# A change to a kernel

A Trainium2 kernel in raw Bass. Each change is traced through the code before it is run; then its result is given, and at the end why.

## The inputs

From the reference program:

~~~python
kernel_name = 'mk_vit_tower_cls_d2_tok_img1024_r4_85823e'
~~~

The reference program's inputs, by name, type and shape:

~~~text
x: float32 [8, 256, 64, 2]
cls_tok: float32 [1, 1, 256]
L0_tok_log_dt: float32 [256]
L0_tok_inv_A_real: float32 [256, 64]
L0_tok_A_imag: float32 [256, 64]
L0_tok_B_ri: float32 [256, 64, 2]
L0_attn_W_qkv: float32 [256, 768]
L0_attn_b_qkv: float32 [768]
L0_attn_W_proj: float32 [256, 256]
L0_attn_b_proj: float32 [256]
L0_ffn_Wr: float32 [256, 8]
L0_ffn_W1: float32 [8, 256, 384]
L0_ffn_W2: float32 [8, 384, 256]
L0_ffn_W3: float32 [8, 256, 384]
L1_attn_in_proj_w: float32 [768, 256]
L1_attn_in_proj_b: float32 [768]
L1_attn_out_proj_w: float32 [256, 256]
L1_attn_out_proj_b: float32 [256]
L1_attn_Qp_w: float32 [64, 256]
L1_attn_Qp_b: float32 [64]
L1_attn_Kp_w: float32 [64, 256]
L1_attn_Kp_b: float32 [64]
L1_attn_Vp_w: float32 [256, 256]
L1_attn_Vp_b: float32 [256]
L1_attn_lam: float32 []
L1_attn_ff1_w: float32 [1024, 256]
L1_attn_ff1_b: float32 [1024]
L1_attn_ff2_w: float32 [256, 1024]
L1_attn_ff2_b: float32 [256]
L1_attn_ln1_g: float32 [256]
L1_attn_ln1_b: float32 [256]
L1_attn_ln2_g: float32 [256]
L1_attn_ln2_b: float32 [256]
L1_ffn_w_gate: float32 [704, 256]
L1_ffn_w_up: float32 [704, 256]
L1_ffn_w_down: float32 [256, 704]
~~~

## The kernel

This version passes the check below. Parts that the changes do not touch are left out, as marked.

~~~python
import math
from contextlib import ExitStack
import concourse.bass as bass
from concourse import mybir
ALU = mybir.AluOpType
ACT = mybir.ActivationFunctionType
AX = mybir.AxisListType
F32 = mybir.dt.float32
I32 = mybir.dt.int32
ds = bass.ds
P = 128
BATCH = 8
# ... lines 13 to 23 left out
        self.base, self.before, self.n = 0, 0, 0
    def begin(self):
        self.before, self.n = self.base + self.n, 0
# ... lines 27 to 98 left out
    ps = pb("tk_ps", [P, 8, 512])
# ... lines 100 to 379 left out
def banded_attention(nc, mem, w, loads, sem, sb, pb):
# ... lines 381 to 391 left out
    S = sb("ba_s", [P, 2, 2, TOK])
# ... lines 393 to 397 left out
    pt = sb("ba_pt", [P, 2, 2 * P])
# ... lines 399 to 404 left out
    ps = pb("ba_ps", [P, 8, 512])
    XB, QB, KB, VB, CB, YB = 0, 1, 3, 5, 6, 7
    names = ("xn_ready", "x_ps", "xt_ready", "xc_ready", "q_ps", "k_ps", "qk_sb", "v_ps", "v_sb", "s_ps",
             "s_sb", "max_ready", "e_ready", "pt_ps", "pt_sb", "o_ps", "on_ready", "ot_ps", "ot_sb", "y_ps", "y_free",
# ... lines 409 to 413 left out
    with nc.Block() as block:
# ... lines 415 to 448 left out
        def _(act):
# ... lines 450 to 466 left out
            def body(u, p, first, more):
                act.wait_ge(z["s_ps"], u + 1)
# ... lines 469 to 472 left out
                act.wait_ge(z["max_ready"], u + 1)
                for t in range(2):
                    nc.scalar.activation(E[:, p, t, :], S[:, p, t, :], ACT.Exp, bias=nm[:, p, t:t + 1],
                                         accum_out=sums[:, p, t:t + 1]).then_inc(z["e_ready"], 1)
                act.wait_ge(z["pt_ps"], u + 1)
                nc.scalar.activation(pt[:, :, :], ps[:, KB, :].rearrange("p (c q) -> p c q", c=2), ACT.Copy
# ... lines 479 to 499 left out
        def _(dve):
# ... lines 501 to 503 left out
            normalise(nc, mem, CLS, xnc[:, :]).then_inc(z["xn_ready"], 1)
            def front(u):
                normalise(nc, mem, 2 * u, xn[:, 0, :])
                normalise(nc, mem, 2 * u + 1, xn[:, 1, :]).then_inc(z["xn_ready"], 1)
# ... lines 508 to 513 left out
            def body(u, p, first, more):
# ... lines 515 to 519 left out
                nc.vector.tensor_reduce(nm[:, p, :], S[:, p], AX.X, ALU.max, negate=True
                                        ).then_inc(z["max_ready"], 1)
                if more:
                    values(u + 1)
                dve.wait_ge(z["e_ready"], 2 * u + 2)
# ... lines 525 to 569 left out
        def _(pe):
            pe.wait_ge(z["xn_ready"], 1)
# ... lines 572 to 575 left out
            def front(u, p, first):
                pe.wait_ge(z["xn_ready"], u + 2)
# ... lines 578 to 601 left out
            def body(u, p, first, more):
# ... lines 603 to 608 left out
                last.then_inc(z["s_ps"], 1)
# ... lines 610 to 615 left out
                pe.wait_ge(z["e_ready"], 2 * u + 2)
# ... lines 617 to 620 left out
                last.then_inc(z["pt_ps"], 1)
                pe.wait_ge(z["pt_sb"], u + 1)
                for t in range(2):
                    for c in range(2):
                        last = nc.tensor.matmul(ps[:, VB, t * SEQ:(t + 1) * SEQ], pt[:, c, t * P:(t + 1) * P],
# ... lines 626 to 679 left out
def experts(nc, mem, w, loads, sem, sb, pb):
# ... lines 681 to 707 left out
    sl = sb("ex_sl", [P, 2, WID])
# ... lines 709 to 712 left out
    ps = pb("ex_ps", [P, 8, 512])
    XB, LB = 0, 1
    HB, GB, CB, YB = 0, 2, 4, 5
    names = ("xn_ready", "x_ps", "xs_ready", "xt_ready", "lg_ps", "lg_free", "vst", "pst", "norm_ready",
# ... lines 717 to 722 left out
    with nc.Block() as block:
# ... lines 724 to 843 left out
        def _(dve):
# ... lines 845 to 855 left out
            normalise(nc, mem, 1, xn[:, 1, :]).then_inc(z["xn_ready"], 1)
            def take_high(u):
                high_part(nc.vector, xm[:, :, :], xs[:, :, :]).then_inc(z["xm_ready"], 1)
            with dve.Fori(1, BATCH) as u:
                dve.wait_ge(z["x_ps"], u)
                normalise(nc, mem, 2 * u, xn[:, 0, :])
                normalise(nc, mem, 2 * u + 1, xn[:, 1, :]).then_inc(z["xn_ready"], 1)
# ... lines 863 to 865 left out
            normalise(nc, mem, CLS, xn[:, 0, :]).then_inc(z["xn_ready"], 1)
# ... lines 867 to 965 left out
        def _(pe):
# ... lines 967 to 974 left out
            with pe.Fori(0, BATCH) as u:
                pe.wait_ge(z["xn_ready"], u + 1)
# ... lines 977 to 988 left out
            pe.wait_ge(z["xn_ready"], BATCH + 1)
# ... lines 990 to 1033 left out
                for m in range(KC):
                    cols = slice(j * SEQ + m * P, j * SEQ + (m + 1) * P)
                    last = split_product(nc, ps[:, YB + m, 0:WID], [t[:, p, 2, cols] for t in wsp],
                                         [t[:, i % 3, :] for t in ghl], start=(j == 0), stop=(j == NJ - 1))
                last.then_inc(z["down_ps"], 1)
            def turn_sums(u):
                pe.wait_ge(z["acc_done"], (NE - 1) * BATCH + u + 1)
                if u:
                    pe.wait_ge(z["t_done"], u)
                for t in range(2):
                    for m in range(KC):
                        last = nc.tensor.transpose(ps[:, 7, t * SEQ + m * P:t * SEQ + (m + 1) * P],
                                                   acc[:, u, m, 1 + t * P:1 + (t + 1) * P], ident[:, :])
                last.then_inc(z["t_ps"], 1)
            def body(e, p, first, more):
                for i in range(UNITS):
                    if i + 1 < UNITS:
                        up(e, p, i + 1, first)
                    elif more:
                        up(e + 1, 1 - p, 0, False)
                    down(e, p, i, first)
                    if not more and i % NJ == 0 and i // NJ >= 3:
                        turn_sums(i // NJ - 3)
            up(0, 0, 0, True)
            pipelined(pe, NE, body)
            for u in range(BATCH - 3, BATCH):
                turn_sums(u)
            pe.wait_ge(z["ym_ready"], NE * BATCH)
            for k in range(KC):
                last = nc.tensor.transpose(ps[0:BATCH, YB, k * P:(k + 1) * P], acc[:, :, k, 0], ident[:, :])
            last.then_inc(z["t_ps"], 1)
def fused_attention(nc, mem, w, loads, sem, sb, pb):
    ident, zt = mem["ident"], mem["z"]
    NH, DH, R, KEEP, FILL = 16, 16, 64, 51, 5
    SLOTS = NH + 1
    NC4 = 4
    ROUNDS = -(-KEEP // 8)
    LAST = KEEP - 8 * (ROUNDS - 1)
    W5 = TOK + FILL
    xn = sb("fa_xn", [P, 2, SEQ])
    xnc = sb("fa_xnc", [P, SEQ])
    xTc = sb("fa_xTc", [P, KC, BATCH])
    xT = sb("fa_xT", [P, KC, TOK])
    wqk, bqk = w["qk"], w["bqk"]
    qT = sb("fa_qT", [P, 2, NC4, TOK])
    kT = sb("fa_kT", [P, 2, NC4, TOK])
    kall = sb("fa_kall", [P, BATCH, NC4, TOK])
    qc = sb("fa_qc", [P, NC4, BATCH])
    q2 = sb("fa_q2", [R, TOK])
    q2c = sb("fa_q2c", [R, BATCH])
    k2 = sb("fa_k2", [R, BATCH, TOK])
    v = sb("fa_v", [P, BATCH, 2, 2 * SEQ])
    vc = sb("fa_vc", [P, BATCH, 2 * SEQ])
    E = sb("fa_e", [P, 2, 2, TOK])
    e0 = sb("fa_e0", [P, 2, 2, NH])
    E2 = sb("fa_e2", [P, 2, W5])
    WK = sb("fa_wk", [P, 2, 2, W5])
    top = sb("fa_top", [P, 8])
    rep = sb("fa_rep", [P, 8])
    nm = sb("fa_nm", [P, 2, 2])
    sums = sb("fa_sums", [P, 2, SLOTS, 2])
    kept = sb("fa_kept", [P, 2])
    r2 = sb("fa_r2", [P, 2, 2])
    rs = sb("fa_rs", [P, NH, 2])
    pt = sb("fa_pt", [P, 2, 2, 2 * P])
    cx = sb("fa_cx", [P, 2, SEQ])
    sp_ = sb("fa_sp", [P, 2, SEQ])
    cT = sb("fa_cT", [P, KC, 2 * P])
    sg = sb("fa_sg", [P, 2])
    sbo = sb("fa_sbo", [P, SEQ])
    hm = sb("fa_hm", [P, NC4, NH])
    dm = sb("fa_dm", [P, KC, NH])
    QM = [t[:, :, :, :].rearrange("p a c t -> p (a c t)")[:, 0:2 * BATCH * BATCH * NH].rearrange(
        "p (c b e h) -> p c b e h", c=2, b=BATCH, e=BATCH) for t in (qT, kT)]
    q2m = sb("fa_q2m", [R, BATCH, BATCH])
    ptf = pt[:, :, :, :].rearrange("p a c q -> p (a c q)")
    ptc = ptf[:, 0:3 * P].rearrange("p (c r) -> p c r", c=3)
    pt2c = ptf[:, 3 * P:3 * P + 3 * BATCH].rearrange("p (c b) -> p c b", c=3)
    cc = cx[:, :, :].rearrange("p t n -> p (t n)")[:, 0:KC * BATCH * NH].rearrange(
        "p (m b h) -> p m b h", m=KC, b=BATCH)
# ... lines 1114 to 1120 stand in the diff
             "ptc_ps", "ptc_sb", "oc_ps", "oc_ready", "yc_ps", "dve_go", "pool_go")
    z = {n: sem("fa_" + n) for n in names}
    def image(t, u):
        return t[:, u] if isinstance(u, int) else t[:, ds(u, 1)]
    def f_before(u, s, first=False, more=True):
        finished = sum(f < s for f in FINISH_SLOTS)
        if isinstance(u, int) and u == BATCH:
            return 14 + 14 + 17 * (BATCH - 2) + 3 + finished
        if not more:
            return 17 * u + 11 + finished
        if first:
            return 14 + s - finished
        return 17 * u + 11 + s
    FINISH_SLOTS = (2, 4, 6)
    FRONT = {0: "x", 1: "q0", 3: "q1", 5: "q2", 7: "q3", 8: "k0", 9: "k1", 10: "k2", 11: "v0", 12: "k3",
             13: "v1", 14: "Q", 15: "v2", 16: "K"}
    LATE = (3, 7)
    INITIAL = {name: i for i, name in enumerate(FRONT.values())}
    ROUNDS_AT = {1: (0,), 4: (1,), 5: (2,), 6: (3,), 7: (4,), 8: (5, 6), 9: (7,), 11: (8,), 12: (9, 10),
                 13: (11,), 14: (12, 13)}
    KEPT_AT = {10: 0, 16: 1}
    with nc.Block() as block:
        @block.sync
        def _(sp):
            for dst, src in loads:
                sp.dma_start(dst, src).then_inc(z["fetched"], 16)
            sp.wait_ge(z["fetched"], 16 * len(loads))
        @block.gpsimd
        def _(pool):
            clear_spent(pool, mem)
            s = Steps(pool, z["pst"])
            g = nc.gpsimd
            def step(ins):
                s(ins)
                s.wait()
            reciprocal_deviation(nc, pool, mem, s)
            pool.sem_inc(z["norm_ready"], 1)
            step(g.tensor_scalar(bqk[:, 0:NC4], bqk[:, 0:NC4], 0.25, None, ALU.mult))
            step(g.tensor_scalar(w["bq2"][:, 0:1], w["bq2"][:, 0:1], 0.125, None, ALU.mult))
            pool.sem_inc(z["w_ready"], 1)
            pool.wait_ge(z["sig_ready"], 1)
            step(g.tensor_scalar(sbo[:, :], w["bo"][:, :], sg[:, 0:1], None, ALU.mult))
            pool.sem_inc(z["sbo_ready"], 1)
            def base(u):
                pool.wait_ge(z["xn_ready"], u + 2)
                g.tensor_tensor(zt[:, ds(2 * u, 2), :], xn[:, :, :], bc(sbo[:, :], 1, 2), ALU.add
                                ).then_inc(z["zb_ready"], 1)
            def class_column(u):
                pool.sem_inc(z["pool_go"], 1)
                g.tensor_copy(xT[:, :, 0:1], xTc[:, :, ds(u, 1)]).then_inc(z["xc_ready"], 1)
            def keys(u, p, idx):
                pool.wait_ge(z["f_free"], idx)
                pool.sem_inc(z["pool_go"], 1)
                g.tensor_copy(kall[:, ds(u, 1), :, :], kT[:, p, :, :]).then_inc(z["kall_done"], 1)
            def sparse_sum(u):
                pool.wait_ge(z["sp_ready"], u + 1)
                g.tensor_tensor(zt[:, ds(2 * u, 2), :], zt[:, ds(2 * u, 2), :], sp_[:, :, :], ALU.add
                                ).then_inc(z["zs_done"], 1)
            def body(u, p, first, more):
                for sl in range(SLOTS):
                    if sl == 1 and more:
                        base(u + 1)
                        pool.wait_ge(z["f_free"], f_before(u, 1, first, more))
                        class_column(u + 1)
                    if sl == 5 and not first:
                        sparse_sum(u - 1)
                    if sl == 13 and more:
                        keys(u + 1, 1 - p, f_before(u, 13, first, more))
                    if sl:
                        pool.wait_ge(z["e_ready"], u * SLOTS + sl + 1)
                        if sl == 1 and not first:
                            pool.wait_ge(z["ctx_done"], u)
                        pool.sem_inc(z["pool_go"], 1)
                        g.tensor_copy(e0[:, p, :, sl - 1], E[:, (p + sl) % 2, :, 0]).then_inc(z["e0_done"], 1)
            base(0)
            pool.wait_ge(z["xct_sb"], 1)
            class_column(0)
            keys(0, 0, INITIAL["k3"] + 1)
            step(g.memset(hm[:, :, :], 1.0))
            step(g.affine_select(out=hm[:, :, :], in_=hm[:, :, :], compare_op=ALU.is_ge, fill=0.0, base=0,
# ... lines 1201 to 1205 left out
                                 pattern=[[128, KC], [-16, NH]], channel_multiplier=1))
            step(g.affine_select(out=dm[:, :, :], in_=dm[:, :, :], compare_op=ALU.is_ge, fill=0.0, base=15,
                                 pattern=[[-128, KC], [16, NH]], channel_multiplier=-1))
            step(g.memset(zt[:, CLS, :], 0.0))
            step(g.tensor_tensor(zt[0:BATCH, CLS, :], xnc[0:BATCH, :], sbo[0:BATCH, :], ALU.add))
            pipelined(pool, BATCH, body)
            sparse_sum(BATCH - 1)
            pool.wait_ge(z["e_ready"], BATCH * SLOTS)
            for j in range(2):
                step(g.memset(QM[j], 0.0))
                for b in range(BATCH):
                    step(g.tensor_tensor(QM[j][:, :, b, b, :], bc(qc[:, 2 * j:2 * j + 2, b], 2, NH),
                                         hm[:, 2 * j:2 * j + 2, :], ALU.mult))
            step(g.tensor_tensor(q2m[:, :, :], bc(q2c[:, :], 2, BATCH), mem["eye8"][0:R, :, :], ALU.mult))
            pool.sem_inc(z["qm_ready"], 1)
        @block.scalar
        def _(act):
            cp = nc.scalar.activation
            act.wait_ge(z["norm_ready"], 1)
            cp(sg[:, 1:2], w["lam"][:, :], ACT.Exp, scale=-1.0).then_inc(z["ast"], 1)
            act.wait_ge(z["xct_ps"], 1)
            cp(xTc[:, :, :], ps[:, CB, 0:KC * BATCH].rearrange("p (k b) -> p k b", k=KC), ACT.Copy
               ).then_inc(z["xct_sb"], 1)
            act.wait_ge(z["w_ready"], 1)
            def take_front(u, p, name, before):
                if name[0] == "v":
                    return
                act.wait_ge(z["f_ps"], before + 1)
                src = ps[:, FB, 0:TOK]
                if name == "x":
                    cp(xT[:, :, 1:TOK], ps[:, FB, :].rearrange("p (k t) -> p k t", k=KC), ACT.Copy
                       ).then_inc(z["f_free"], 1)
                elif name[0] == "q":
                    c = int(name[1])
                    cp(qc[:, c, ds(u, 1)], src[:, 0:1], ACT.Identity, bias=bqk[:, c:c + 1], scale=0.25)
                    cp(qT[:, p, c, :], src, ACT.Identity, bias=bqk[:, c:c + 1], scale=0.25
                       ).then_inc(z["f_free"], 1)
                elif name[0] == "k":
                    c = int(name[1])
                    cp(kT[:, p, c, :], src, ACT.Identity, bias=bqk[:, NC4 + c:NC4 + c + 1]
                       ).then_inc(z["f_free"], 1)
                elif name == "Q":
                    cp(q2c[:, ds(u, 1)], src[0:R, 0:1], ACT.Identity, bias=w["bq2"][:, 0:1], scale=0.125)
                    cp(q2[:, :], src[0:R], ACT.Identity, bias=w["bq2"][:, 0:1], scale=0.125
                       ).then_inc(z["f_free"], 1)
                else:
                    cp(k2[:, ds(u, 1), :], src[0:R], ACT.Identity, bias=w["bq2"][:, 1:2]
                       ).then_inc(z["f_free"], 1)
            def turned_context(before):
                act.wait_ge(z["f_ps"], before + 1)
                cp(cT[:, :, :], ps[:, FB, :].rearrange("p (m t) -> p m t", m=KC), ACT.Copy
                   ).then_inc(z["f_free"], 1)
            def take_probs(u, sl, p):
                act.wait_ge(z["pt_ps"], u * SLOTS + sl - 1)
                cp(pt[:, (p + sl) % 2], ps[:, PB + (p + sl) % 2, :].rearrange("p (c q) -> p c q", c=2), ACT.Copy
                   ).then_inc(z["pt_act"], 1)
            def body(u, p, first, more):
                for sl in range(SLOTS):
                    b = f_before(u, sl, first, more)
                    if more and sl in FRONT:
                        if sl == 8 and not first:
                            act.wait_ge(z["kall_done"], u)
                        take_front(u + 1, 1 - p, FRONT[sl], b)
                    if sl == 4 and not first:
                        turned_context(b)
                    n = u * SLOTS + sl
                    act.wait_ge(z["max_ready"], n + 1)
                    par = (p + sl) % 2
                    if sl == 0:
                        if not first:
                            act.wait_ge(z["wk_ready"], u)
                    else:
                        if sl >= 3:
                            act.wait_ge(z["pt_ps"], n - 2)
                            act.wait_ge(z["e0_done"], u * NH + sl - 2)
                        elif not first:
                            act.wait_ge(z["pt_ps"], n - 2 if sl == 2 else n - 2)
                            act.wait_ge(z["e0_done"], u * NH)
                    for t in range(2):
                        dst = E2[:, t, 0:TOK] if sl == 0 else E[:, par, t, :]
# ... lines 1286 to 1297 stand in the diff
               ).then_inc(z["ec_ready"], 1)
            cp(E2[0:BATCH, 0, 0:TOK], ps[0:BATCH, SB + 1, 0:TOK], ACT.Exp, bias=nm[0:BATCH, 0, 1:2],
               accum_out=sums[0:BATCH, 0, 0, 1:2]).then_inc(z["ec_ready"], 1)
            act.wait_ge(z["ptc_ps"], 1)
            cp(ptc[:, 0:2, :], ps[:, PB, 0:2 * P].rearrange("p (c r) -> p c r", c=2), ACT.Copy
               ).then_inc(z["ptc_sb"], 1)
            cp(ptc[0:1, 2, :], ps[0:1, PB, 2 * P:3 * P], ACT.Copy).then_inc(z["ptc_sb"], 1)
            act.wait_ge(z["ptc_ps"], 2)
            cp(pt2c[:, 0:2, :], ps[:, PB + 1, 0:2 * BATCH].rearrange("p (c r) -> p c r", c=2), ACT.Copy
               ).then_inc(z["ptc_sb"], 1)
            cp(pt2c[0:1, 2, :], ps[0:1, PB + 1, 2 * BATCH:3 * BATCH], ACT.Copy).then_inc(z["ptc_sb"], 1)
        @block.vector
        def _(dve):
            tt, ts, stt = nc.vector.tensor_tensor, nc.vector.tensor_scalar, nc.vector.scalar_tensor_tensor
            s = Steps(dve, z["vst"], 0)
            s(nc.vector.memset(rep[:, LAST:8], -1.0))
            s(nc.vector.memset(E2[:, :, TOK:W5], -1.0))
            dve.wait_ge(z["ast"], 1)
            s(ts(sg[:, 0:1], sg[:, 1:2], 1.0, None, ALU.add))
            s.wait()
            s(nc.vector.reciprocal(sg[:, 0:1], sg[:, 0:1]))
            s.wait()
            s(ts(sg[:, 1:2], sg[:, 0:1], -1.0, 1.0, ALU.mult, ALU.add))
            s.wait()
            dve.sem_inc(z["sig_ready"], 1)
            dve.wait_ge(z["norm_ready"], 1)
            normalise(nc, mem, CLS, xnc[:, :]).then_inc(z["xn_ready"], 1)
            def front(u):
                if not isinstance(u, int):
                    dve.wait_ge(z["zb_ready"], u)
                elif u:
                    dve.wait_ge(z["zb_ready"], u)
                normalise(nc, mem, 2 * u, xn[:, 0, :])
                normalise(nc, mem, 2 * u + 1, xn[:, 1, :]).then_inc(z["xn_ready"], 1)
            def values(u, t, before):
                dve.wait_ge(z["f_ps"], before + 1)
                dst = v[:, ds(u, 1), t, :] if t < 2 else vc[:, ds(u, 1), :]
                tt(dst, ps[:, FB, :], w["bv"][:, :], ALU.add).then_inc(z["f_free"], 1)
            def keep_round(r, src, dst, tp, rp):
                dve.sem_inc(z["dve_go"], 1)
                s(nc.vector.max(out=tp, in_=src if r == 0 else dst))
                s.wait()
                if r == ROUNDS - 1:
                    s(nc.vector.tensor_copy(rp[:, 0:LAST], tp[:, 0:LAST]))
                    s.wait()
                    tp = rp
                dve.sem_inc(z["dve_go"], 1)
                s(nc.vector.match_replace(out=dst, in_to_replace=tp, in_values=src if r == 0 else dst,
                                          imm_value=-2.0))
                s.wait()
            def kept_weights(src, dst, total, keptv, rv, om):
                s(stt(dst, dst, -1.5, src, ALU.is_lt, ALU.mult))
                s.wait()
                s(nc.vector.tensor_reduce(keptv, dst, AX.X, ALU.add))
                s.wait()
                s(stt(keptv, total, 1e-9, keptv, ALU.mult, ALU.add))
                s.wait()
                s(nc.vector.reciprocal(keptv, keptv))
                s.wait()
# ... lines 1357 to 1362 stand in the diff
                dve.wait_ge(z["ctx_ps"], u + 1)
                dve.wait_ge(z["e0_done"], NH * (u + 1))
                heads = [cx[:, t, :].rearrange("p (h d) -> p h d", h=NH) for t in range(2)]
                row = image(vc, u)
                row = (row if isinstance(u, int) else row.rearrange("p a n -> p (a n)"))[:, 0:SEQ]
                row = row.rearrange("p (h d) -> p h d", h=NH)
                for t in range(2):
                    s(tt(heads[t], row, bc(e0[:, p, t, :], 2, DH), ALU.mult))
                s.wait()
                s(tt(cx[:, :, :], cx[:, :, :], ps[:, CB, :].rearrange("p (t n) -> p t n", t=2), ALU.add))
                s.wait()
                dve.sem_inc(z["ctx_done"], 1)
            def scale_context(u, p):
                heads = [cx[:, t, :].rearrange("p (h d) -> p h d", h=NH) for t in range(2)]
                for t in range(2):
                    s(tt(heads[t], heads[t], bc(rs[:, :, t], 2, DH), ALU.mult))
                s.wait()
                dve.sem_inc(z["cx_ready"], 1)
            def sparse(u, p, before):
                dve.wait_ge(z["f_ps"], before + 1)
                for t in range(2):
                    s(stt(sp_[:, t, :], vc[:, ds(u, 1), SEQ:2 * SEQ], WK[:, p, t, 0:1],
                          ps[:, FB, t * SEQ:(t + 1) * SEQ], ALU.mult, ALU.add))
                s.wait()
                dve.sem_inc(z["f_free"], 1)
            def scale_sparse(u, p):
                for t in range(2):
                    s(ts(sp_[:, t, :], sp_[:, t, :], r2[:, p, t:t + 1], None, ALU.mult))
                s.wait()
                dve.sem_inc(z["sp_ready"], 1)
            def add_dense(u, before):
                dve.wait_ge(z["f_ps"], before + 1)
                dve.wait_ge(z["zs_done"], u + 1)
                s(tt(zt[:, ds(2 * u, 2), :], zt[:, ds(2 * u, 2), :],
                     ps[:, FB, :].rearrange("p (t d) -> p t d", t=2), ALU.add))
                s.wait()
                dve.sem_inc(z["f_free"], 1)
            def statistics(u):
# ... lines 1401 to 1410 stand in the diff
                s.per = FINISH + ROUND_STEPS
                s.unit(u)
                if not first:
                    s.base = s.base - FINISH
                for sl in range(SLOTS):
                    b = f_before(u, sl, first, more)
                    n = u * SLOTS + sl
                    if sl == 0 and more:
                        front(u + 1)
                    if not first and sl == 3:
                        sparse(u - 1, 1 - p, f_before(u, 2, first, more))
                    if not first and sl == 7:
                        add_dense(u - 1, f_before(u, 6, first, more))
                    dve.wait_ge(z["s_ps"], n + 1)
# ... lines 1425 to 1432 stand in the diff
                        if sl == 2:
                            context(u - 1, 1 - p)
                        if sl == 3:
                            scale_context(u - 1, 1 - p)
                        if sl == 4:
                            scale_sparse(u - 1, 1 - p)
                        if sl == 9:
                            statistics(u - 1)
                    if sl == 1:
                        dve.wait_ge(z["e_ready"], u * SLOTS + 1)
                    for t, r in (divmod(r, ROUNDS) for r in ROUNDS_AT.get(sl, ())):
                        keep_round(r, E2[:, t, :], WK[:, p, t, :], top[:, :], rep[:, :])
                    if sl in KEPT_AT:
                        t = KEPT_AT[sl]
                        kept_weights(E2[:, t, 0:TOK], WK[:, p, t, 0:TOK], sums[:, p, 0, t:t + 1], kept[:, t:t + 1],
                                     r2[:, p, t:t + 1], sg[:, 1:2])
                        if t:
                            dve.sem_inc(z["wk_ready"], 1)
                if first:
                    assert s.n == ROUND_STEPS, (s.n, ROUND_STEPS)
                else:
                    s.end()
            front(0)
            for t in range(3):
                values(0, t, INITIAL["v" + str(t)])
            s.begin()
# ... lines 1459 to 1465 stand in the diff
            scale_sparse(BATCH - 1, 1)
            add_dense(BATCH - 1, f_before(BATCH, 6))
            statistics(BATCH - 1)
            B8 = slice(0, BATCH)
            dve.wait_ge(z["sc_ps"], 1)
            s(nc.vector.tensor_reduce(nm[:, 0, 0:1], ps[:, SB, 0:TOK], AX.X, ALU.max, negate=True))
            dve.wait_ge(z["s2c_ps"], 1)
            s(nc.vector.tensor_reduce(nm[B8, 0, 1:2], ps[B8, SB + 1, 0:TOK], AX.X, ALU.max, negate=True))
            s.wait()
            dve.sem_inc(z["mc_ready"], 1)
            dve.wait_ge(z["ec_ready"], 1)
            s(nc.vector.reciprocal(rs[:, 0, 0:1], sums[:, 0, 0, 0:1]))
            s.wait()
            s(ts(E[:, 0, 0, :], E[:, 0, 0, :], rs[:, 0, 0:1], None, ALU.mult))
            s.wait()
            dve.sem_inc(z["pc_ready"], 1)
            dve.wait_ge(z["ec_ready"], 2)
            for r in range(ROUNDS):
                keep_round(r, E2[B8, 0, :], WK[B8, 0, 0, :], top[B8, :], rep[B8, :])
            kept_weights(E2[B8, 0, 0:TOK], WK[B8, 0, 0, 0:TOK], sums[B8, 0, 0, 1:2], kept[B8, 0:1], r2[B8, 0, 0:1],
                         sg[B8, 1:2])
            s(ts(WK[B8, 0, 0, 0:TOK], WK[B8, 0, 0, 0:TOK], r2[B8, 0, 0:1], None, ALU.mult))
            s.wait()
            dve.sem_inc(z["p2c_ready"], 1)
            dve.wait_ge(z["oc_ps"], 1)
            for b in range(BATCH):
                s(tt(cc[:, :, b, :], ps[:, SB + 2, 0:KC * BATCH * NH].rearrange(
                    "p (m b h) -> p m b h", m=KC, b=BATCH)[:, :, b, :], dm[:, :, :], ALU.mult))
            s.wait()
            s(nc.vector.tensor_reduce(oc[:, 0], cc, AX.X, ALU.add))
            s.wait()
            s(ts(oc[:, 0], oc[:, 0], sg[:, 0:1], None, ALU.mult))
            s(nc.vector.tensor_copy(oc[:, 1], ps[:, SB + 3, 0:KC * BATCH].rearrange("p (m b) -> p m b", m=KC)))
            s.wait()
            dve.sem_inc(z["oc_ready"], 1)
            dve.wait_ge(z["yc_ps"], 1)
            for j in range(2):
                s(tt(zt[B8, CLS, :], zt[B8, CLS, :], ps[B8, CB + j, 0:SEQ], ALU.add))
                s.wait()
            s(nc.vector.bn_stats(mem["bn"][:, CLS, :], zt[:, CLS, :]))
            s.wait()
            aggregate(nc, mem)
        @block.tensor
        def _(pe):
            mm = nc.tensor.matmul
            pe.wait_ge(z["xn_ready"], 1)
            for k in range(KC):
                last = nc.tensor.transpose(ps[:, CB, k * BATCH:(k + 1) * BATCH], xnc[0:BATCH, k * P:(k + 1) * P],
                                           ident[0:BATCH, 0:BATCH])
            last.then_inc(z["xct_ps"], 1)
            def front_step(u, name, before):
                if not isinstance(before, int) or before:
                    pe.wait_ge(z["f_free"], before)
                if name == "x":
                    pe.wait_ge(z["xn_ready"], u + 2)
                    for k in range(KC):
                        for t in range(2):
                            last = nc.tensor.transpose(ps[:, FB, k * 2 * P + t * P:k * 2 * P + (t + 1) * P],
                                                       xn[:, t, k * P:(k + 1) * P], ident[:, :])
                elif name[0] in "qkQK":
                    if name == "q0":
                        pe.wait_ge(z["xc_ready"], u + 1)
                        pe.wait_ge(z["w_ready"], 1)
                    for k in range(KC):
                        if name[0] in "qk":
                            c = int(name[1]) + (NC4 if name[0] == "k" else 0)
                            lhs = wqk[:, k, c * P:(c + 1) * P]
                        else:
                            lhs = w["qk2"][:, k, (R if name == "K" else 0):(R if name == "K" else 0) + R]
                        last = mm(ps[0:lhs.shape[1], FB, 0:TOK], lhs, xT[:, k, :], start=(k == 0),
                                  stop=(k == KC - 1))
                else:
                    t = int(name[1])
                    for k in range(KC):
                        lhs = xT[:, k, 1 + t * P:1 + (t + 1) * P] if t < 2 else xT[:, k, 0:1].broadcast_to([P, P])
                        last = mm(ps[:, FB, :], lhs, w["v"][:, k, :], start=(k == 0), stop=(k == KC - 1))
                last.then_inc(z["f_ps"], 1)
            def scores(u, sl, p, first):
                par = (p + sl) % 2
                n = u * SLOTS + sl
                if sl == 0:
                    pe.wait_ge(z["f_free"], f_before(u, 0, first, True))
                if sl >= 2 or not first:
                    pe.wait_ge(z["e_ready"], n - 1)
                for t in range(2):
                    cols = slice(1 + t * P, 1 + (t + 1) * P)
                    if sl == 0:
                        last = mm(ps[:, SB + 2 * par + t, 0:TOK], q2[:, cols],
                                  k2[:, u] if isinstance(u, int) else k2[:, ds(u, 1), :], start=True, stop=True)
                    else:
                        c, j = divmod(sl - 1, 4)
                        rows = slice(32 * j, 32 * j + DH)
                        last = mm(ps[:, SB + 2 * par + t, 0:TOK], qT[rows, p, c, cols], kT[rows, p, c, :],
# ... lines 1559 to 1570 stand in the diff
                if sl == 1:
                    pe.wait_ge(z["wk_ready"], u)
                else:
                    pe.wait_ge(z["e_ready"], n)
                if not (isinstance(u, int) and u == 0 and sl < 4):
                    probs_taken(u, sl - 2)
                for c in range(2):
                    for t in range(2):
                        cols = slice(1 + c * P, 1 + (c + 1) * P)
                        src = WK[:, 1 - p, t, cols] if sl == 1 else E[:, 1 - par, t, cols]
                        last = nc.tensor.transpose(ps[:, PB + par, (c * 2 + t) * P:(c * 2 + t + 1) * P], src,
                                                   ident[:, :])
                last.then_inc(z["pt_ps"], 1)
            def weighted(u, sl, p, before=None):
                par = (p + sl - 1) % 2
                n = u * SLOTS + sl
                probs_taken(u, sl - 1)
                if sl == 2:
                    pe.wait_ge(z["f_free"], before)
                if sl == 3 and not (isinstance(u, int) and u == 0):
                    pe.wait_ge(z["ctx_done"], u)
                img, hd = (u - 1, sl + 14) if sl < 3 else (u, sl - 3)
                for t in range(2):
                    for c in range(2):
                        cols = slice(SEQ, 2 * SEQ) if sl == 2 else slice(hd * DH, (hd + 1) * DH)
                        rhs = v[:, img, c, cols] if isinstance(img, int) else v[:, ds(img, 1), c, cols]
                        dst = (ps[:, FB, t * SEQ:(t + 1) * SEQ] if sl == 2 else
                               ps[:, CB, t * SEQ + hd * DH:t * SEQ + (hd + 1) * DH])
                        last = mm(dst, pt[:, par, c, t * P:(t + 1) * P], rhs, start=(c == 0), stop=(c == 1))
                if sl == 2:
                    last.then_inc(z["f_ps"], 1)
                elif sl == 1:
                    last.then_inc(z["ctx_ps"], 1)
            def turn_context(u, before):
                pe.wait_ge(z["cx_ready"], u + 1)
                pe.wait_ge(z["f_free"], before)
                for m in range(KC):
                    for t in range(2):
                        last = nc.tensor.transpose(ps[:, FB, (m * 2 + t) * P:(m * 2 + t + 1) * P],
                                                   cx[:, t, m * P:(m + 1) * P], ident[:, :])
                last.then_inc(z["f_ps"], 1)
            def project(before):
                pe.wait_ge(z["f_free"], before)
                for t in range(2):
                    for m in range(KC):
                        last = mm(ps[:, FB, t * SEQ:(t + 1) * SEQ], cT[:, m, t * P:(t + 1) * P], w["o"][:, m, :],
                                  start=(m == 0), stop=(m == KC - 1))
                last.then_inc(z["f_ps"], 1)
            def body(u, p, first, more):
                for sl in range(SLOTS):
                    b = f_before(u, sl, first, more)
                    scores(u, sl, p, first)
                    if more and sl in FRONT and sl not in LATE:
                        front_step(u + 1, FRONT[sl], b)
                    if not first or sl >= 2:
                        turn_probs(u, sl, p)
                    if not first or sl >= 3:
                        weighted(u, sl, p, b)
                    if more and sl in LATE:
                        front_step(u + 1, FRONT[sl], b)
                    if not first and sl == 4:
                        turn_context(u - 1, b)
                    if not first and sl == 6:
                        project(b)
            for i, name in enumerate(FRONT.values()):
                front_step(0, name, i)
            pipelined(pe, BATCH, body)
            turn_probs(BATCH, 0, 0)
            weighted(BATCH, 0, 0)
            turn_probs(BATCH, 1, 0)
            weighted(BATCH, 1, 0)
            weighted(BATCH, 2, 0, f_before(BATCH, 2))
            turn_context(BATCH - 1, f_before(BATCH, 4))
            project(f_before(BATCH, 6))
            pe.wait_ge(z["qm_ready"], 1)
            pe.wait_ge(z["kall_done"], BATCH)
            pe.wait_ge(z["e_ready"], BATCH * SLOTS)
            for b in range(BATCH):
                for c in range(NC4):
                    last = mm(ps[:, SB, 0:TOK], QM[c // 2][:, c % 2, b].rearrange("p b h -> p (b h)"), kall[:, b, c, :],
# ... lines 1651 to 1656 left out
            for rows, src, bank, name in ((P, E[:, 0, 0, :], PB, "pc_ready"),
                                          (BATCH, WK[0:BATCH, 0, 0, :], PB + 1, "p2c_ready")):
# ... lines 1659 to 1694 left out
    ps = pb("ff_ps", [P, 8, 512])
# ... lines 1696 to 1900 left out
    sl = sb("qf_sl", [P, HI])
# ... lines 1902 to 1908 left out
    ps = pb("qf_ps", [P, 8, 512])
# ... lines 1910 to 2243 left out
~~~

## The check

Each version is built for the chip and then run in the instruction-level simulator with its race detector on. The run must end, and the outputs must be finite and agree with the reference within bounds. A version can fail by a data race, a semaphore race, a deadlock, NaN or inf, wrong values, a read of memory that it has not written, or a refusal by the build. The simulator fills memory that was never written with NaN and refuses most reads of bytes that still belong to an earlier tile. The race detector takes semaphore waits and drains, with what follows from them, as order. Queue order serves between TensorE's matmuls and transposes, except in the row-tile case below; on another engine it does not order a compute instruction's write after an earlier compute instruction's read, whatever the distance. It also counts as data races, when nothing orders them, two engines on one PSUM bank and 32-partition quadrant, reads included; two matmuls from different row tiles of one tiling mode into one bank and quadrant; and two Pool instructions in which different Q7 cores both read or both write the same 16 partitions, the cores being counted from each operand's start partition. A wait on an engine's compute instruction covers its earlier compute instructions. Most reads of SBUF or PSUM bytes last written under another tensor's name are refused, padding included.

## Change 1, to the kernel above

~~~diff
--- before.py
+++ after.py
@@ -1114,7 +1114,7 @@
     oc = sb("fa_oc", [P, 2, KC, BATCH])
     ps = pb("fa_ps", [P, 8, 512])
     SB, PB, CB, FB = 0, 4, 6, 7
-    names = ("xn_ready", "zb_ready", "s_ps", "max_ready", "e_ready", "e0_done", "pt_ps", "pt_act", "pt_dve", "ctx_ps",
+    names = ("xn_ready", "zb_ready", "s_ps", "max_ready", "e_ready", "e0_done", "pt_ps", "pt_act", "ctx_ps",
              "ctx_done", "f_ps", "f_free", "cx_ready", "sp_ready", "zs_done", "vst", "pst", "ast", "norm_ready",
              "xct_ps", "xct_sb", "xc_ready", "kall_done", "fetched", "w_ready", "sig_ready", "sbo_ready",
              "rounds", "wk_ready", "qm_ready", "sc_ps", "s2c_ps", "mc_ready", "ec_ready", "pc_ready", "p2c_ready",
@@ -1286,12 +1286,13 @@
                         last = cp(dst, ps[:, SB + 2 * par + t, 0:TOK], ACT.Exp, bias=nm[:, par, t:t + 1],
                                   accum_out=sums[:, p, sl, t:t + 1])
                     last.then_inc(z["e_ready"], 1)
-                    if sl % 2 == 0 and not (first and sl < 2):
+                    if not (first and sl < 2):
                         take_probs(u, sl, p)
             for i, name in enumerate(FRONT.values()):
                 take_front(0, 0, name, i)
             pipelined(act, BATCH, body)
             take_probs(BATCH, 0, 0)
+            take_probs(BATCH, 1, 0)
             turned_context(f_before(BATCH, 4))
             act.wait_ge(z["mc_ready"], 1)
             cp(E[:, 0, 0, :], ps[:, SB, 0:TOK], ACT.Exp, bias=nm[:, 0, 0:1], accum_out=sums[:, 0, 0, 0:1]
@@ -1357,6 +1358,7 @@
                 s(ts(rv, keptv, om, None, ALU.mult))
                 s.wait()
             def context(u, p):
+                dve.wait_ge(z["e_ready"], (u + 1) * SLOTS)
                 s(nc.vector.reciprocal(rs[:, :, :], sums[:, p, 1:SLOTS, :]))
                 s.wait()
                 s(ts(rs[:, :, :], rs[:, :, :], sg[:, 0:1], None, ALU.mult))
@@ -1401,10 +1403,6 @@
                 for t in range(2):
                     s(nc.vector.bn_stats(mem["bn"][:, ds(2 * u + t, 1), :], zt[:, ds(2 * u + t, 1), :]))
                 s.wait()
-            def take_probs(u, sl, p):
-                dve.wait_ge(z["pt_ps"], u * SLOTS + sl - 1)
-                nc.vector.tensor_copy(pt[:, (p + sl) % 2], ps[:, PB + (p + sl) % 2, :].rearrange(
-                    "p (c q) -> p c q", c=2)).then_inc(z["pt_dve"], 1)
             FINISH = 14
             ROUND_STEPS = 2 * (2 * ROUNDS + 1) + 10
             def body(u, p, first, more):
@@ -1425,8 +1423,6 @@
                     par = (p + sl) % 2
                     nc.vector.tensor_reduce(nm[:, par, :], ps[:, SB + 2 * par:SB + 2 * par + 2, 0:TOK], AX.X,
                                             ALU.max, negate=True).then_inc(z["max_ready"], 1)
-                    if sl % 2 == 1 and not (first and sl < 2):
-                        take_probs(u, sl, p)
                     if more and FRONT.get(sl, "")[:1] == "v":
                         values(u + 1, int(FRONT[sl][1]), b)
                     if not first:
@@ -1459,7 +1455,6 @@
             pipelined(dve, BATCH, body)
             s.after(BATCH)
             s.base -= FINISH
-            take_probs(BATCH, 1, 0)
             context(BATCH - 1, 1)
             scale_context(BATCH - 1, 1)
             sparse(BATCH - 1, 1, f_before(BATCH, 2))
@@ -1559,12 +1554,7 @@
                                   start=True, stop=True)
                 last.then_inc(z["s_ps"], 1)
             def probs_taken(u, sl):
-                if sl < 0:
-                    u, sl = u - 1, sl + SLOTS
-                if sl % 2 == 0:
-                    pe.wait_ge(z["pt_act"], (SLOTS + 1) // 2 * u + sl // 2)
-                else:
-                    pe.wait_ge(z["pt_dve"], SLOTS // 2 * u + (sl - 1) // 2)
+                pe.wait_ge(z["pt_act"], SLOTS * u + sl - 1)
             def turn_probs(u, sl, p):
                 par = (p + sl) % 2
                 n = u * SLOTS + sl
~~~

### Trace

1. The hunks in order.
 - The names list loses `"pt_dve"`.
 - ACT body: the guard drops `sl % 2 == 0`, so odd slots are copied too (PSUM banks 4 and 5 into `pt`, `pt_act`).
 - ACT tail: `take_probs(BATCH, 1, 0)` is added.
 - DVE `context`: gains `dve.wait_ge(z["e_ready"], (u + 1) * SLOTS)`.
 - DVE `take_probs`, its call in the body and its tail call are removed, and with them the waits `pt_ps >= u * SLOTS + sl - 1`.
 - PE `probs_taken` becomes one wait, `pt_act >= SLOTS * u + sl - 1`.

2. Names. `z` is built from `names`, so any remaining `z["pt_dve"]` would fail. The printed lines that used it are all in the diff. The PE tail lines 1651-1656 and 1659 onward are left out and cannot be checked.

3. Count of `pt_act`. Image 0 takes slots 2 to 16, 15 copies. Images 1 to 7 take 17 each, 119, so 134. The tail adds two, giving 136. After copy (u, sl) the count is 17u + sl - 1: (0,2) gives 1, (1,0) gives 16, (7,16) gives 134, (8,1) gives 136. That is the new formula, and one engine makes every increment in order.

4. Each use of `probs_taken`.
 - `turn_probs(0,4)` asks for (0,2), value 1, the last user of that bank. Slots below 4 of image 0 are skipped, and their banks are fresh.
 - `turn_probs(u,0)` passes sl = -2: 17u - 3, which is copy (u-1,15): 17(u-1) + 14 = 17u - 3. The removed `sl < 0` branch is not needed, because 17 slots run on linearly.
 - `turn_probs(u,1)` passes -1: 17u - 2, copy (u-1,16).
 - `weighted(u,0)` also passes -1, the copy just before it.
 - `weighted(8,2)` passes 1: 136, which the added tail call supplies.
 Int times a loop value already occurred as `(SLOTS + 1) // 2 * u`. The thresholds meet the counts.

5. Does `take_probs` wait for the right transpose? `pt_ps` after `turn_probs(u,sl)` is also 17u + sl - 1, the first being (0,2) at 1. The tail asks for 135 and 136, raised by `turn_probs(8,0)` and `(8,1)`. Bank parity is `PB + (p + sl) % 2` on both sides.

6. Overwriting `pt`. Copy (u,sl) writes the half read by `weighted(u, sl-1)`, which read copy sl-2. PE issues that `weighted` before `turn_probs(u,sl)`, whose last transpose carries the increment. The Trainium skill's tensor-engine page says matmuls start and complete in program order, so the `pt_ps` wait covers the read. Two ACT writes to one half are separated by the same chain.

7. Can ACT now block on something that needs a later ACT step? At the end of slot sl ACT waits for `turn_probs(u,sl)`. That needs `scores(u,sl)` (`e_ready` n - 1), `e_ready` n from the preceding slot, copy sl - 2, and any early front step with its `f_free` count. ACT's front copy precedes its exp, so all are earlier on ACT. In slot 1 the transpose waits for `wk_ready` u, for which ACT already waited in slot 0.

8. Slots where PE does late work before ACT may continue. Slot 3: ACT begins with `q1`, which PE issues after `weighted(u,3)`. That needs copy 2 (end of ACT slot 2) and `ctx_done` u. `context(u-1)` in DVE slot 2 needs `e_ready` 17u, `ctx_ps` u from `weighted(u,1)` (copy 0), and `e0_done` 16u; all exist.
 Slot 4: `turned_context` waits for `turn_context`, after `weighted(u,4)`, which needs copy 3. ACT makes copy 3 at the end of slot 3, and its wait on `turn_probs(u,3)` precedes `weighted(u,3)` on PE, so nothing circles.
 Slot 7: `q3` follows `weighted(u,7)` and copy 6, and the `f_free` from `add_dense`, which follows `project` in slot 6 and Pool's `sparse_sum`. No cycle is found.

9. What did the removed DVE waits protect? First `sums`: `context` reads `sums[:, p, 1:SLOTS]`, whose slot 16 entry ACT writes last. The new wait gives 17u inside body u and 136 in the tail, exactly the end of that image's exps, and 136 is the total. So that read is ordered.

10. Next `nm[:, par, :]`, overwritten by DVE every second slot. `s_ps` n + 1 comes from `scores`, which waited for `e_ready` n - 1, the exp of slot n - 2. ACT's bias read is therefore finished.
 `WK[:, p]`, rewritten two images later from slot 1: PE reads it in `turn_probs(u+1,1)`, before `scores(u+1,2)`, whose `s_ps` DVE waits for.
 `E2`: DVE rounds keep their own wait, `u * SLOTS + 1`, at slot 1.
 `xn`, overwritten by `front(u+1)` in slot 0: from image 1 on, PE's reads were one image earlier, before many `s_ps` increments, and in image 0 they precede the `f_ps` counts that `values(0, t, ...)` waited for; Pool's are covered by `zb_ready`.
 `cx`: PE's transposes of the former image precede later scores. `sp_`: Pool's read is covered by `zs_done`.

11. Did PE rely on `pt_dve` for DVE's results or reads? `v` is guarded by `f_free`, with `scores` slot 0 waiting `f_before(u,0)`. `CB` is guarded by `ctx_done` at slot 3, `FB` by `f_free`, `WK` by `wk_ready`, `cx` by `cx_ready`. The score banks are freed by `e_ready`, which follows `max_ready`. Nothing printed loses its guard.

12. DVE step counts. The removed copies incremented `pt_dve`, not `vst`, so `FINISH = 14` and `ROUND_STEPS` are unaffected. The new wait is no step.

13. Operands and banks. The ACT copy from PSUM to `pt` is the form already used on even slots. Banks 4 and 5 are now touched only by PE and ACT, ordered by `pt_ps` and `pt_act`. In the tail, PE's class transposes into them follow `weighted(8,2)`, which waited for 136. ACT's `ptc` writes follow `ptc_ps`, after all reads of `pt`.

14. Weighing. The riskiest accesses are DVE's read of slot 16's `sums`, closed by the new `e_ready` wait, and the odd-slot copies in ACT's queue, where steps 7 and 8 find no cycle. The remaining doubt is the unprinted tail lines. The forecast is that the version passes.

Verdict before the run: it passes the check (chance of passing: 93 in 100).

### Result

The version passed the check.

## Why change 1 passed

A near version failed with a data race:

~~~text
RaceCondition: Single-core race (core 0)
READ(fa_sums) without proper synchronization with prior op WRITE(fa_sums) which is Activation instruction #1166, but this READ is only synchronized with Activation instructions through #1165.
Prior Instruction I-8625 : ACT Activation wait:S[fa_e0_done]>=125 out=[dt.float32@fa_e_set:[[1028, 128], [1, 257]], dt.float32@fa_sums_set+64:[[68, 128], [1, 1]]] in=[dt.float32@fa_ps_set:[[4096, 128], [1, 257]], dt.float32@fa_nm_set:[[4, 128], [1, 1]], 1, 0] func=ActivationFunctionType.Exp 
Current Instruction I-9859 : DVE Reciprocal out=[dt.float32@fa_rs_set:[[32, 128], [1, 32]]] in=[dt.float32@fa_sums_set+36:[[68, 128], [1, 32]]]  update:S[fa_vst]++1
~~~

From that version to this one:

~~~diff
--- before.py
+++ after.py
@@ -1359,4 +1359,5 @@
                 s.wait()
             def context(u, p):
+                dve.wait_ge(z["e_ready"], (u + 1) * SLOTS)
                 s(nc.vector.reciprocal(rs[:, :, :], sums[:, p, 1:SLOTS, :]))
                 s.wait()
~~~

The change could most easily have broken at the reciprocal in `context(BATCH - 1, 1)`, which reads `sums[:, p, 1:SLOTS, :]` before any `ctx_ps` or `e0_done` wait.

In the passing kernel the tail call `take_probs(BATCH, 1, 0)` on DVE waited for `pt_ps` at 8 * 17 + 1 - 1 = 136. The transposes behind that count had waited for `e_ready` 136, so every exp was done. The change removes that call, and `dve.wait_ge(z["e_ready"], (u + 1) * SLOTS)`, 136 for u = 7, replaces its protection.

The near version lacks that one line. DVE's last related wait is then `s_ps` 136, from `scores(7, 16)`, which waited for `e_ready` only at n - 1 = 134, the exps through slot 14. The message agrees: the write is at offset 64 = 34 + 2 * 15, which is half 1, slot 15, t = 0, and its `e0_done` wait is 7 * 16 + 15 - 2 = 125. The read starts at 36 = 34 + 2, slot 1.

Inside the loop the line adds nothing needed: DVE's slot-1 wait `u * SLOTS + 1` already covers the preceding image.

The rule comes from the message: a read must be ordered after the activation that wrote the bytes. The near run shows this race; the full version's pass shows the line closes it.

On a chip. No chip run of this version is shown, and a pass in the simulator leaves that open.

The trace in hindsight. The forecast was right. Step 9 decided it: it asked what the removed DVE waits protected, named `sums`, and closed it with the new wait, 136 in the tail. It did not separate the tail, where the wait is essential, from the loop bodies, where DVE was already covered. 

The `pt_act` recount holds: 15 + 119 + 2 = 136, and the linear formula meets each copy. Steps 2 and 13 rested partly on the left-out PE tail lines. For those runs in the simulator the pass settles a remaining `pt_dve` use, a deadlock around the odd-slot copies, and the class-tail bank accesses.

To carry over. When a copy is moved off an engine, list what its removed semaphore wait also covered for that engine's later reads, and check the tail after the loop separately, since later iterations' waits no longer help there.
